# A change to a kernel

A Trainium2 kernel in Tile. Each change is traced through the code before it is run; then its result is given, and at the end why.

## The inputs

From the reference program:

~~~python
kernel_name = 'mk_conv_seq_d4_conv_nhwc64_59bde8'
~~~

The reference program's inputs, by name, type and shape:

~~~text
x: float32 [4, 64, 64, 64]
L0_conv_Wq: float32 [64, 64]
L0_conv_bq: float32 [64]
L0_conv_Wk: float32 [64, 64]
L0_conv_bk: float32 [64]
L0_conv_Wv: float32 [64, 64]
L0_conv_bv: float32 [64]
L0_conv_gamma: float32 [1]
L1_conv_w_theta: float32 [64, 8]
L1_conv_w_phi: float32 [64, 8]
L1_conv_w_g: float32 [64, 32]
L1_conv_w_o: float32 [32, 64]
L1_conv_b_o: float32 [64]
L1_conv_u_theta: float32 [8]
L1_conv_u_phi: float32 [8]
L1_conv_u_g: float32 [32]
L1_conv_u_o: float32 [64]
L1_conv_sigma: float32 []
L2_conv_gn_w: float32 [64]
L2_conv_gn_b: float32 [64]
L2_conv_Wq: float32 [64, 64]
L2_conv_bq: float32 [64]
L2_conv_Wk: float32 [64, 64]
L2_conv_bk: float32 [64]
L2_conv_Wv: float32 [64, 64]
L2_conv_bv: float32 [64]
L2_conv_Wp: float32 [64, 64]
L2_conv_bp: float32 [64]
L3_conv_gamma: float32 [64]
L3_conv_beta: float32 [64]
L3_conv_wq: float32 [64, 64]
L3_conv_bq: float32 [64]
L3_conv_wk: float32 [64, 64]
L3_conv_bk: float32 [64]
L3_conv_wv: float32 [64, 64]
L3_conv_bv: float32 [64]
L3_conv_wp: float32 [64, 64]
L3_conv_bp: float32 [64]
~~~

## The kernel

This version passes the check below. Parts that the changes do not touch are left out, as marked.

~~~python
from contextlib import ExitStack
import concourse.bass as bass
import concourse.tile as tile
from concourse import mybir
from concourse.bass import ds
from concourse.masks import make_identity
FP = mybir.dt.float32
I32 = mybir.dt.int32
AF = mybir.ActivationFunctionType
ALU = mybir.AluOpType
AX = mybir.AxisListType
PSUM = bass.MemoryType.PSUM
SUM_MIN, SUM_MAX = 1e-25, 1e30
def general_path(tc: tile.TileContext, a: dict, out: bass.AP):
    ctx = ExitStack()
    with ctx:
        nc = tc.nc
        x = a["x"]
        B, H, W, C = x.shape
        N = H * W
        P = 128
        NB = N // P
        CH = 1024
        NCH = N // CH
        const = ctx.enter_context(tc.tile_pool(name="const", bufs=1))
        small = ctx.enter_context(tc.tile_pool(name="small", bufs=4))
        xin_p = ctx.enter_context(tc.tile_pool(name="xin", bufs=2))
        xa_p = ctx.enter_context(tc.tile_pool(name="xa", bufs=2))
        qk_p = ctx.enter_context(tc.tile_pool(name="qk", bufs=1))
        v_p = ctx.enter_context(tc.tile_pool(name="v", bufs=2))
        p_p = ctx.enter_context(tc.tile_pool(name="p", bufs=9))
        pt_p = ctx.enter_context(tc.tile_pool(name="pt", bufs=3))
        o_p = ctx.enter_context(tc.tile_pool(name="o", bufs=2))
        ps_s = ctx.enter_context(tc.tile_pool(name="ps_s", bufs=2, space=PSUM))
        ps_t = ctx.enter_context(tc.tile_pool(name="ps_t", bufs=2, space=PSUM))
        ps_o = ctx.enter_context(tc.tile_pool(name="ps_o", bufs=2, space=PSUM))
        def s_tile():
            return ps_s.tile([P, CH], FP, tag="s", name="s")
        def t_tile():
            return ps_t.tile([P, 512], FP, tag="t", name="t")
        def o_tile():
            return ps_o.tile([P, 512], FP, tag="o", name="o")
        def load_x(b):
            t = xin_p.tile([P, NB, C], FP, tag="xin", name="xin")
            half = NB // 2
            src = x[b].rearrange("h w c -> (h w) c").rearrange("(t p) c -> p t c", p=P)
            nc.sync.dma_start(t[:, :half, :], src[:, :half, :])
            nc.sync.dma_start(t[:, half:, :], src[:, half:, :])
            return t
        xin = load_x(0)
        def ctile(shape, name):
            return const.tile(shape, FP, tag=name, name=name)
        def column(dst, src):
            nc.scalar.dma_start(dst, src.rearrange("(c o) -> c o", o=1))
        def rows(dst, src):
            nc.scalar.dma_start(dst, src.partition_broadcast(dst.shape[0]))
        ident = ctile([P, P], "ident")
        make_identity(nc, ident)
        ones = ctile([C, C], "ones")
        nc.gpsimd.memset(ones, 1.0)
        avg2 = ctile([C, C], "avg2")
        nc.gpsimd.memset(avg2, 1.0 / (2 * N))
        avg3 = ctile([C, 8, C // 8], "avg3")
        nc.gpsimd.memset(avg3, 1.0 / (C // 8 * N))
        for base, mult in ((0, 1), (C // 8 - 1, -1)):
            nc.gpsimd.affine_select(
                out=avg3, in_=avg3, compare_op=ALU.is_ge, fill=0.0, base=base,
                pattern=[[-mult * (C // 8), 8], [0, C // 8]], channel_multiplier=mult,
            )
        avg3 = avg3.rearrange("p g j -> p (g j)")
        def twice(name, src):
            t = ctile([C, 2, C], name)
            for i in range(2):
                nc.scalar.dma_start(t[:, i, :], src)
            return t.rearrange("p i f -> p (i f)")
        def column_twice(name, src):
            t = ctile([P, 1], name)
            for i in range(2):
                column(t[i * C : (i + 1) * C, :], src)
            return t
        wq0, wk0 = twice("wq0", a["L0_conv_Wq"]), twice("wk0", a["L0_conv_Wk"])
        bq0, bk0 = column_twice("bq0", a["L0_conv_bq"]), column_twice("bk0", a["L0_conv_bk"])
# ... lines 83 to 132 left out
            def col(name):
                return ctile([r, 1], f"{name}_{n}")
            def inverse_norm(dst, squares):
                nc.scalar.activation(dst, squares, AF.Sqrt)
                nc.vector.tensor_scalar(dst, dst, 1e-12, None, ALU.add)
                nc.vector.reciprocal(dst, dst)
# ... lines 139 to 162 left out
        wth1, wpg1 = ctile([C, 64], "wth1"), ctile([C, 96], "wpg1")
        nc.gpsimd.memset(wth1, 0.0)
        nc.gpsimd.memset(wpg1, 0.0)
        wo1 = ctile([D2 + 1, C], "wo1")
        nc.scalar.dma_start(wo1[D2 : D2 + 1, :], a["L1_conv_b_o"].rearrange("(o c) -> o c", o=1))
# ... lines 168 to 171 left out
        def scores(dst, q, blk, k, c, kk, step):
            for i in range(2):
                r = slice(i * step, i * step + kk)
                nc.tensor.matmul(
                    dst[:, ds(i * 512, 512)],
                    q[r, ds(blk * P, P)],
                    k[r, ds(c * CH + i * 512, 512)],
                    start=True, stop=True,
                )
        def project(dst, w, rhs, m, evacuate):
            for c in range(NCH):
                s = s_tile()
                for i in range(2):
                    nc.tensor.matmul(
                        s[:m, ds(i * 512, 512)], w, rhs[:, ds(c * CH + i * 512, 512)],
                        start=True, stop=True,
                    )
                evacuate(c, dst, s)
        def biased(bias):
            def evacuate(c, dst, s):
                if c % 2 == 0:
                    nc.vector.tensor_scalar(dst[:, ds(c * CH, CH)], s, bias, None, ALU.add)
                else:
                    nc.scalar.activation(dst[:, ds(c * CH, CH)], s, AF.Identity, bias=bias)
            return evacuate
        def values(v, w, bias, rhs):
            for g in range(NB // 8):
                t = t_tile().rearrange("p (i f) -> p i f", f=C)
                for i in range(8):
                    nc.tensor.matmul(t[:, i, :], rhs[:, ds((g * 8 + i) * P, P)], w, start=True, stop=True)
                nc.vector.tensor_tensor(
                    v[:, g * 8 : g * 8 + 8, 0:C], t, bias.unsqueeze(1).to_broadcast([P, 8, C]), ALU.add
                )
        def attention(q, k, v, kk, step, nch, d, group, finish):
            units = NB * nch
            st = {}
            nms, os, on = {}, {}, {}
            late = {}
            def stage_s(u):
                blk, c = divmod(u, nch)
                if c == 0:
                    nms[blk] = small.tile([P, nch], FP, tag=f"nm{nch}", name="nm")
                s = s_tile()
                scores(s, q, blk, k, c, kk, step)
                return s
            def stage_exp(u, s):
                blk, c = divmod(u, nch)
                nm = nms[blk]
                nc.vector.tensor_reduce(nm[:, c : c + 1], s, AX.X, ALU.max, negate=True)
                p = p_p.tile([P, CH], FP, tag="p", name="p")
                nc.scalar.activation(p, s, AF.Exp, bias=nm[:, c : c + 1])
                return p
            def stage_t(u, p):
                pt = pt_p.tile([P, 8, P], FP, tag="pt", name="pt")
                for h in range(2):
                    t = t_tile().rearrange("p (i f) -> p i f", f=P)
                    for i in range(4):
                        nc.tensor.transpose(t[:, i, :], p[:, ds((4 * h + i) * P, P)], ident)
                    if h == 0:
                        nc.vector.tensor_copy(pt[:, 0:4, :], t)
                    else:
                        nc.scalar.copy(pt[:, 4:8, :], t)
                return pt
            def stage_av(u, pt):
                blk, c = divmod(u, nch)
                if c == 0:
                    os[blk] = o_tile()
# ... lines 239 to 243 left out
                if c == nch - 1:
                    combine(blk, o)
                    g, i = divmod(blk, group)
                    if i == group - 1:
                        late.setdefault(u + 4, []).append(g)
            def combine(blk, o):
                nm = nms.pop(blk)
                del os[blk]
                g, i = divmod(blk, group)
                if i == 0:
                    on[g] = o_p.tile([P, group, d], FP, tag=f"on{d}", name="on")
                if nch == 1:
                    total = o[:, 0, :]
                else:
                    least = small.tile([P, 1], FP, tag="least", name="least")
                    nc.vector.tensor_reduce(least, nm, AX.X, ALU.min)
                    wgt = small.tile([P, nch], FP, tag="wgt", name="wgt")
                    nc.scalar.activation(wgt, nm, AF.Exp, bias=least, scale=-1.0)
                    ow = small.tile([P, nch, d], FP, tag="ow", name="ow")
                    nc.vector.tensor_tensor(
                        ow, o, wgt.unsqueeze(2).to_broadcast([P, nch, d]), ALU.mult
                    )
                    total = small.tile([P, d], FP, tag="total", name="total")
                    nc.vector.tensor_reduce(total, ow.rearrange("p c f -> p f c"), AX.X, ALU.add)
                rz = small.tile([P, 1], FP, tag="rz", name="rz")
                nc.vector.reciprocal(rz, total[:, d - 1 : d])
                nc.vector.tensor_scalar(on[g][:, i, :], total, rz, None, ALU.mult)
            for u in range(units + 6):
                if u < units:
                    s = stage_s(u)
                if 0 <= u - 1 < units:
                    st["pt", u - 1] = stage_t(u - 1, st.pop(("p", u - 1)))
                if u < units:
                    st["p", u] = stage_exp(u, s)
                if 0 <= u - 2 < units:
                    stage_av(u - 2, st.pop(("pt", u - 2)))
                for g in late.pop(u - 2, ()):
                    finish(g, on.pop(g))
            assert not late and not on
        def transposed(o, d, name):
            t = t_tile()
            for i in range(4):
                nc.tensor.transpose(t[:d, ds(i * P, P)], o[:, i, :], ident)
            oT = o_p.tile([d, 512], FP, tag=name, name=name)
            nc.scalar.copy(oT, t[:d, :])
            return oT
        def big(name):
            return qk_p.tile([P, N], FP, tag=name, name=name)
        def xa(name):
            return xa_p.tile([C, N], FP, tag="xa", name=name)
        def layer0(xin):
            xT = xa("x0")
            for g in range(NB // 4):
                t = t_tile()
                for i in range(4):
                    nc.tensor.transpose(t[:C, ds(i * P, P)], xin[:, g * 4 + i, :], ident)
                (nc.vector.tensor_copy if g % 2 else nc.scalar.copy)(xT[:, ds(g * 512, 512)], t[:C, :])
            q, k = big("q"), big("k")
            project(q, wq0, xT, P, biased(bq0))
            project(k, wk0, xT, P, biased(bk0))
            v = v_p.tile([P, NB, C + 1], FP, tag="v", name="v0")
            values(v, wv0, bv0, xT)
            acc = [o_tile(), o_tile(), t_tile(), t_tile()]
            LAG = 6
            ps, vs, nms, zs = {}, {}, {}, {}
            for u in range(NB * NCH + LAG):
                if u < NB * NCH:
                    i, c = divmod(u, NCH)
                    if c == 0:
                        nms[i] = small.tile([P, NCH], FP, tag="nm0", name="nm0")
                        zs[i] = small.tile([P, NCH], FP, tag="z0", name="z0")
# ... lines 315 to 318 left out
                    p = ps[u] = p_p.tile([P, CH], FP, tag="p", name="p")
                    nc.scalar.activation(p, s, AF.Exp, bias=nm[:, c : c + 1], accum_out=z[:, c : c + 1])
                    if c == NCH - 1:
                        least = small.tile([P, 1], FP, tag="least", name="least")
                        nc.vector.tensor_reduce(least, nm, AX.X, ALU.min)
                        wgt = small.tile([P, NCH], FP, tag="wgt", name="wgt")
                        nc.scalar.activation(wgt, nm, AF.Exp, bias=least, scale=-1.0)
                        nc.vector.tensor_tensor(z, z, wgt, ALU.mult)
                        rz = small.tile([P, 1], FP, tag="rz", name="rz")
                        nc.vector.tensor_reduce(rz, z, AX.X, ALU.add)
                        nc.vector.reciprocal(rz, rz)
                        nc.vector.tensor_scalar(wgt, wgt, rz, None, ALU.mult)
                        vs[i] = o_p.tile([P, NCH, C], FP, tag="vs", name="vs")
                        nc.gpsimd.tensor_tensor(
                            vs[i],
                            v[:, i, 0:C].unsqueeze(1).to_broadcast([P, NCH, C]),
                            wgt.unsqueeze(2).to_broadcast([P, NCH, C]),
                            ALU.mult,
                        )
                        del nms[i], zs[i]
                if u >= LAG:
                    i, c = divmod(u - LAG, NCH)
                    p = ps.pop(u - LAG)
                    for h in range(2):
                        nc.tensor.matmul(
                            acc[c][h * C : (h + 1) * C, :], vs[i][:, c, :], p[:, ds(h * 512, 512)],
                            start=(i == 0), stop=(i == NB - 1),
                        )
            x1 = xa("x1")
            for c in range(NCH):
                for h in range(2):
                    cols = ds(c * CH + h * 512, 512)
                    nc.vector.scalar_tensor_tensor(
                        x1[:, cols], acc[c][h * C : (h + 1) * C, :], gamma0, xT[:, cols], ALU.mult, ALU.add
                    )
            return x1
        def layer1(x1):
            q, k = big("q"), big("k")
            def plain(c, dst, s):
                (nc.vector.tensor_copy if c % 2 else nc.scalar.copy)(dst[:64, ds(c * CH, CH)], s[:64, :])
            def pooled(c, dst, s):
                nc.vector.tensor_reduce(
                    dst[:96, ds(c * (CH // 4), CH // 4)].rearrange("p (a b) -> p a b", b=W // 2),
                    s[:96, :].rearrange("p (a i b j) -> p a b i j", i=2, b=W // 2, j=2),
                    AX.XY, ALU.max,
                )
            project(q, wth1, x1, 64, plain)
            project(k, wpg1, x1, 96, pooled)
            M = N // 4
            g = v_p.tile([P, M // P, D2 + 1], FP, tag="g", name="g1")
            nc.gpsimd.memset(g[:, :, D2 : D2 + 1], 1.0)
            t = t_tile().rearrange("p (i f) -> p i f", f=D2)
            for i in range(M // P):
# ... lines 372 to 374 left out
            def finish(i, o):
                oT = transposed(o, D2 + 1, "oT1")
                cols = ds(i * 512, 512)
                t = t_tile()
                nc.tensor.matmul(t[:C, :], wo1, oT, start=True, stop=True)
                nc.vector.scalar_tensor_tensor(
                    x2[:, cols], t[:C, :], sigma1, x1[:, cols], ALU.mult, ALU.add
                )
            attention(q, k, g, D8, 32, 1, D2 + 1, 4, finish)
            return x2
        def inverse_deviation(dst, var, eps):
            nc.vector.tensor_scalar(dst, var, eps, None, ALU.add)
            nc.scalar.activation(dst, dst, AF.Sqrt)
            nc.vector.reciprocal(dst, dst)
        def layer2(x2):
            G = C // 2
            xc, sq = big("q"), big("k")
            grouped = lambda ap: ap.rearrange("p (g r) -> p g r", g=G)
            stat = small.tile([C, G], FP, tag="stat2", name="stat2")
            mean = small.tile([C, G], FP, tag="mean2", name="mean2")
# ... lines 395 to 398 left out
            nc.vector.tensor_tensor(
                grouped(xc[:C, :]), grouped(x2),
                mean.unsqueeze(2).to_broadcast([C, G, N // G]), ALU.subtract,
            )
            nc.scalar.activation(sq[:C, :], xc[:C, :], AF.Square)
            stat = small.tile([C, G], FP, tag="stat2", name="stat2")
# ... lines 405 to 407 left out
            rstd = small.tile([C, G], FP, tag="rstd2", name="rstd2")
            inverse_deviation(rstd, t[:C, :G], 1e-5)
            fac = small.tile([C, C], FP, tag="fac2", name="fac2")
            nc.vector.tensor_tensor(
                fac.rearrange("p (g j) -> p g j", j=2), gw2.rearrange("p (g j) -> p g j", j=2),
                rstd.unsqueeze(2).to_broadcast([C, G, 2]), ALU.mult,
            )
            xn = xa("xn2").rearrange("p (h c) -> p h c", c=H)
            xnc = xn.rearrange("p h c -> p c h")
            nc.vector.tensor_tensor(
                xnc, xc[:C, :].rearrange("p (c h) -> p c h", h=W),
                fac.unsqueeze(2).to_broadcast([C, H, W]), ALU.mult,
            )
            nc.vector.tensor_tensor(xn, xn, gb2.unsqueeze(1).to_broadcast([C, W, H]), ALU.add)
            q, k = big("q"), big("k")
            v = v_p.tile([P, NB, H + 1], FP, tag="v", name="v2")
            nc.gpsimd.memset(v[:, :, H : H + 1], 1.0)
            for g in range(W // 4):
                t = t_tile().rearrange("p (h i f) -> p h i f", h=4, i=2)
# ... lines 427 to 432 left out
                for i, dst in enumerate((q, k)):
                    nc.vector.tensor_tensor(
                        dst[:, ds(g * 4 * C, 4 * C)].rearrange("p (h f) -> p h f", f=C), t[:, :, i, :],
                        bqk2[:, i, :].unsqueeze(1).to_broadcast([P, 4, C]), ALU.add,
                    )
            xe = xn.rearrange("p (t r) c -> p r t c", r=2)
            for g in range(NB // 8):
                t = t_tile()
                for r in range(2):
                    nc.tensor.matmul(
                        t[r * C : (r + 1) * C, :], wv2, xe[:, r, 8 * g : 8 * g + 8, :], start=True, stop=True
                    )
                nc.scalar.activation(
                    v[:, 8 * g : 8 * g + 8, 0:H], t.rearrange("p (t c) -> p t c", c=H), AF.Identity, bias=bv2
                )
            x3 = xa("x3")
            view = lambda ap: ap.rearrange("p (c t r) -> p r t c", c=H, r=2)
            x2v, x3v = view(x2), view(x3)
            def finish(g, o):
                for r in range(2):
                    t = t_tile()
                    rr = slice(r * C, (r + 1) * C)
                    nc.tensor.matmul(t[:C, :], wp2[rr, :], o[rr, :, 0:H], start=True, stop=True)
                    nc.vector.scalar_tensor_tensor(
                        x3v[:, r, 8 * g : 8 * g + 8, :], t[:C, :].rearrange("p (t c) -> p t c", c=H), bp2,
                        x2v[:, r, 8 * g : 8 * g + 8, :], ALU.add, ALU.add,
                    )
            attention(q, k, v, H, H, NCH, H + 1, 8, finish)
            return x3
        def layer3(x3, dst):
            h, sq = xa("h3"), big("k")
            stat = small.tile([C, 1], FP, tag="stat3", name="stat3")
            nc.vector.tensor_reduce(stat, x3, AX.X, ALU.add)
            t = t_tile()
            nc.tensor.matmul(t[:C, 0:1], avg3, stat, start=True, stop=True)
            mean = small.tile([C, 1], FP, tag="mean3", name="mean3")
            nc.vector.tensor_copy(mean, t[:C, 0:1])
            nc.vector.tensor_scalar(h, x3, mean, None, ALU.subtract)
            stat = small.tile([C, 1], FP, tag="stat3", name="stat3")
            nc.scalar.activation(sq[:C, :], h, AF.Square, accum_out=stat)
            t = t_tile()
            nc.tensor.matmul(t[:C, 0:1], avg3, stat, start=True, stop=True)
            fac = small.tile([C, 1], FP, tag="fac3", name="fac3")
            inverse_deviation(fac, t[:C, 0:1], 1e-3)
            nc.vector.tensor_tensor(fac, fac, g3, ALU.mult)
            nc.vector.tensor_scalar(h, h, fac, b3, ALU.mult, ALU.add)
            q, k = big("q"), big("k")
            project(q, wq3, h, P, biased(bq3))
            project(k, wk3, h, P, biased(bk3))
            v = v_p.tile([P, NB, C + 1], FP, tag="v", name="v3")
            nc.gpsimd.memset(v[:, :, C : C + 1], 1.0)
            values(v, wv3, bv3, h)
            def finish(g, o):
                oT = transposed(o, C + 1, "oT3")
                t = t_tile().rearrange("p (i f) -> p i f", f=C)
                for i in range(4):
                    nc.tensor.matmul(t[:, i, :], oT[:, ds(i * P, P)], wp3, start=True, stop=False)
                    nc.tensor.matmul(
                        t[:, i, :], h[:, ds((g * 4 + i) * P, P)], ident[:C, :C], start=False, stop=True
                    )
                y = o_p.tile([P, 4, C], FP, tag="y", name="y")
                nc.vector.tensor_copy(y, t[:, 0:4, :])
                nc.sync.dma_start(dst[:, g * 4 : g * 4 + 4, :], y)
            attention(q, k, v, C, C, NCH, C + 1, 4, finish)
        nc.vector.tensor_scalar(wq3, wq3, 0.125, None, ALU.mult)
        nc.vector.tensor_scalar(bq3, bq3, 0.125, None, ALU.mult)
        for b in range(B):
            here = xin
            if b + 1 < B:
                xin = load_x(b + 1)
            dst = out[b].rearrange("h w c -> (h w) c").rearrange("(t p) c -> p t c", p=P)
            layer3(layer2(layer1(layer0(here))), dst)
def fast_path(tc: tile.TileContext, a: dict, out: bass.AP, bad):
    nc = tc.nc
    x = a["x"]
    B, H, W, C = x.shape
    N = H * W
    P = 128
    W2 = W // 2
    S = N // 2
    NC = S // 512
    NB = N // P
    D8, D2 = C // 8, C // 2
    ctx = ExitStack()
    pool = lambda name, bufs, **kw: ctx.enter_context(tc.tile_pool(name=name, bufs=bufs, **kw))
    const, small = pool("const", 1), pool("small", 4)
    xin_p, xa_p, qk_p, v_p = pool("xin", 2), pool("xa", 3), pool("qk", 1), pool("v", 2)
    p_p, z_p, o_p = pool("p", 10), pool("z", 2), pool("o", 2)
    ps_s, ps_a = pool("ps_s", 2, space=PSUM), pool("ps_a", 4, space=PSUM)
    def s_tile():
        return ps_s.tile([P, 1024], FP, tag="s", name="s")
    def a_tile(name):
        return ps_a.tile([P, 512], FP, tag="a", name=name)
    def tokens(ap):
        return ap.rearrange("(k r) (i w) c -> r w k i c", r=4, i=2)
    def load_x(b):
        t = xin_p.tile([P, NB // 2, 2, C], FP, tag="xin", name="xin")
        src = tokens(x[b])
        for r in range(4):
            for i in range(2):
                nc.sync.dma_start(t[r * W2 : (r + 1) * W2, :, i, :], src[r, :, :, i, :])
        return t
    def ctile(shape, name):
        return const.tile(shape, FP, tag=name, name=name)
    load = nc.scalar.dma_start
    def column(name, src, reps=2):
        t = ctile([P, 1], name)
        n = P // reps
        for i in range(reps):
            load(t[i * n : (i + 1) * n, :], src.rearrange("(c o) -> c o", o=1))
        return t
    def rows(dst, src):
        load(dst, src.partition_broadcast(dst.shape[0]))
    def diagonal(name, src):
        t = ctile([P, P], name)
        nc.gpsimd.memset(t, 0.0)
        for i in range(2):
            load(t[i * C : (i + 1) * C, i * C : (i + 1) * C], src)
        return t
    def fourfold(name, src):
        t = ctile([P, P], name)
        for i in range(2):
            for j in range(2):
                load(t[i * C : (i + 1) * C, j * C : (j + 1) * C], src)
        return t
    xin = load_x(0)
    ident = ctile([P, P], "ident")
    make_identity(nc, ident)
    ones = ctile([P, P], "ones")
    nc.gpsimd.memset(ones, 1.0)
    ok = ctile([P, 512], "ok")
    nc.gpsimd.memset(ok, 1.0)
    wq0, wk0, wv0 = fourfold("wq0", a["L0_conv_Wq"]), diagonal("wk0", a["L0_conv_Wk"]), diagonal("wv0", a["L0_conv_Wv"])
    bq0, bk0 = column("bq0", a["L0_conv_bq"]), column("bk0", a["L0_conv_bk"])
    bv0 = ctile([P, C], "bv0")
    rows(bv0, a["L0_conv_bv"])
    gamma0 = ctile([P, 1], "gamma0")
    rows(gamma0, a["L0_conv_gamma"])
    avg2 = ctile([P, P], "avg2")
    nc.gpsimd.memset(avg2, 1.0 / (2 * N))
    avg16 = ctile([P, 16, D8], "avg16")
    nc.gpsimd.memset(avg16, 1.0 / (D8 * N))
    for base, mult in ((0, 1), (D8 - 1, -1)):
        nc.gpsimd.affine_select(
            out=avg16, in_=avg16, compare_op=ALU.is_ge, fill=0.0, base=base,
            pattern=[[-mult * D8, 16], [0, D8]], channel_multiplier=mult,
        )
    avg3 = ctile([P, 2, 8, D8], "avg3")
    for i in range(2):
        nc.gpsimd.tensor_tensor(avg3[:, i, :, :], avg16[:, 0:8, :], avg16[:, 8:16, :], ALU.add)
    avg3 = avg3.rearrange("p i g j -> p (i g j)")
    sigma1 = ctile([P, 1], "sigma1")
    rows(sigma1, a["L1_conv_sigma"])
    bo1 = column("bo1", a["L1_conv_b_o"])
    nc.vector.tensor_tensor(bo1, bo1, sigma1, ALU.mult)
    gw2, gb2 = ctile([P, C], "gw2"), ctile([P, C], "gb2")
    rows(gw2, a["L2_conv_gn_w"])
    rows(gb2, a["L2_conv_gn_b"])
    bq2, bk2 = ctile([P, C], "bq2"), ctile([P, C], "bk2")
    rows(bq2, a["L2_conv_bq"])
    rows(bk2, a["L2_conv_bk"])
    nc.vector.tensor_scalar(bq2, bq2, 0.125, None, ALU.mult)
    bv2, bp2 = column("bv2", a["L2_conv_bv"]), column("bp2", a["L2_conv_bp"])
    wq3, wk3, wv3 = diagonal("wq3", a["L3_conv_wq"]), fourfold("wk3", a["L3_conv_wk"]), diagonal("wv3", a["L3_conv_wv"])
    wp3 = diagonal("wp3", a["L3_conv_wp"])
    bq3, bk3, bp3 = column("bq3", a["L3_conv_bq"]), column("bk3", a["L3_conv_bk"]), column("bp3", a["L3_conv_bp"])
    bv3 = ctile([P, C], "bv3")
    rows(bv3, a["L3_conv_bv"])
    g3, b3 = column("g3", a["L3_conv_gamma"]), column("b3", a["L3_conv_beta"])
# ... lines 602 to 622 left out
        def col(name):
            return ctile([P, 1], f"{name}_{n}")
        def inverse_norm(dst, squares):
            nc.scalar.activation(dst, squares, AF.Sqrt)
            nc.vector.tensor_scalar(dst, dst, 1e-12, None, ALU.add)
            nc.vector.reciprocal(dst, dst)
# ... lines 629 to 651 left out
        for dst, part, cols in dsts:
# ... lines 653 to 655 left out
    for t in (wth1, wpg1, *wo1):
        nc.gpsimd.memset(t, 0.0)
    every = slice(0, P)
    half = lambda i: slice(i * C, (i + 1) * C)
    quarter = lambda q: slice(q * 32, q * 32 + 32)
    spectral("theta", [(wth1[half(q % 2), q * 32 : q * 32 + D8], half(q % 2), slice(0, D8)) for q in range(4)])
    spectral("phi", [(wpg1[:, q * 32 : q * 32 + D8], every, slice(0, D8)) for q in range(4)])
    spectral("g", [(wpg1[:, q * 32 + D8 : q * 32 + 2 * D8], every, slice(q * D8, q * D8 + D8)) for q in range(4)])
    spectral(
        "o",
        [(wo1[q // 2][quarter(q), half(q % 2)], quarter(q), slice(0, C)) for q in range(4)],
        factor=sigma1,
    )
    def evacuate(i, dst, src, bias=None):
        if i % 2:
            if bias is None:
                nc.vector.tensor_copy(dst, src)
            else:
                nc.vector.tensor_scalar(dst, src, bias, None, ALU.add)
        elif bias is None:
            nc.scalar.copy(dst, src)
        else:
            nc.scalar.activation(dst, src, AF.Identity, bias=bias)
    def chunk(c):
        return ds(c * 512, 512)
    def project_stacked(dst, w, rhs, bias, odd):
        for j in range(NC // 2):
            s = s_tile()
            for i in range(2):
                nc.tensor.matmul(s[:, chunk(i)], w, rhs[:, chunk(2 * j + i)], start=True, stop=True)
            evacuate(j + odd, dst[:, ds(j * 1024, 1024)], s, bias)
    def project_twice(dst, w, rhs, bias, odd):
        for c in range(NC):
            s = s_tile()
            for i in range(2):
                nc.tensor.matmul(s[:, chunk(i)], w[half(i), :], rhs[half(i), chunk(c)], start=True, stop=True)
            evacuate(c + odd, dst[:, :, chunk(c)], s.rearrange("p (i f) -> p i f", i=2), bias)
    def values(v, w, rhs, bias):
        for g in range(2):
            s = s_tile()
            for k in range(8):
                nc.tensor.matmul(s[:, ds(k * P, P)], rhs[:, ds((g * 8 + k) * P, P)], w, start=True, stop=True)
            nc.vector.tensor_tensor(
                v[:, g * 16 : g * 16 + 16, :], s.rearrange("p (k f) -> p k f", f=C),
                bias.unsqueeze(1).to_broadcast([P, 16, C]), ALU.add,
            )
    def in_range(r, width):
        o, t = ok[:, 0:width], o_p.tile([P, 512], FP, tag="holds", name="holds")[:, 0:width]
        for bound, holds in ((1.0 / SUM_MAX, ALU.is_ge), (1.0 / SUM_MIN, ALU.is_le)):
            nc.gpsimd.tensor_scalar(t, r, bound, None, holds)
            nc.gpsimd.tensor_tensor(o, o, t, ALU.mult)
    def xa(name):
        return xa_p.tile([P, S], FP, tag="xa", name=name)
    def twofold(name):
        return qk_p.tile([P, 2, S], FP, tag=name, name=name)
    def pipeline(n, lag, first, then, hooks):
        for u in range(0, n + lag, 2):
            for i in (u, u + 1):
                if i < n:
                    first(i)
            for i in (u - lag, u - lag + 1):
                if 0 <= i < n:
                    then(i)
                    for f in hooks.pop(i, ()):
                        f()
        for u in sorted(hooks):
            for f in hooks[u]:
                f()
    def layer0(xin):
        xT = xa("x0")
        for g in range(NC):
            t = a_tile("t")
            for i in range(4):
                nc.tensor.transpose(t[:, ds(i * P, P)], xin[:, g * 4 + i, :, :].rearrange("p i c -> p (i c)"), ident)
            evacuate(g, xT[:, chunk(g)], t)
        q, k = twofold("q"), qk_p.tile([P, S], FP, tag="ks", name="k")
        project_twice(q, wq0, xT, bq0, 0)
        project_stacked(k, wk0, xT, bk0, 0)
        v = v_p.tile([P, NB, C], FP, tag="v", name="v")
        values(v, wv0, xT, bv0)
        acc = [a_tile("acc") for _ in range(NC)]
        rz = z_p.tile([P, NB], FP, tag="rz", name="rz")
        ps, vs, zs = {}, {}, {}
        def first(u):
            m, c = divmod(u, NC)
            if c == 0:
                zs[m] = small.tile([P, NC], FP, tag="z0", name="z0")
            s = s_tile()
            for i in range(2):
                nc.tensor.matmul(
                    s[:, chunk(i)], q[half(i), m % 2, ds(m // 2 * P, P)], k[half(i), chunk(c)],
                    start=True, stop=True,
                )
            p = ps[u] = p_p.tile([P, 1024], FP, tag="p", name="p")
            nc.scalar.activation(p, s, AF.Exp, accum_out=zs[m][:, c : c + 1])
            if c == NC - 1:
                z = small.tile([P, 1], FP, tag="zsum", name="zsum")
                nc.vector.tensor_reduce(z, zs.pop(m), AX.X, ALU.add)
                nc.vector.reciprocal(rz[:, m : m + 1], z)
                vs[m] = o_p.tile([P, C], FP, tag="vs", name="vs")
                nc.vector.tensor_scalar(vs[m], v[:, m, :], rz[:, m : m + 1], None, ALU.mult)
        def then(u):
            m, c = divmod(u, NC)
            p = ps.pop(u)
            for i in range(2):
                nc.tensor.matmul(
                    acc[c][half(i), :], vs[m], p[:, chunk(i)], start=(m == 0), stop=(m == NB - 1)
                )
        pipeline(NB * NC, 6, first, then, {})
        in_range(rz, NB)
        x1 = xa("x1")
        for c in range(NC):
            nc.vector.scalar_tensor_tensor(x1[:, chunk(c)], acc[c], gamma0, xT[:, chunk(c)], ALU.mult, ALU.add)
        return x1
    def layer1(x1):
        th = qk_p.tile([P, S], FP, tag="ks", name="th")
        project_stacked(th, wth1, x1, None, 0)
        M = N // 4
        pg = qk_p.tile([P, M], FP, tag="pg", name="pg")
        for c in range(NC):
            s = s_tile()
            for i in range(2):
                nc.tensor.matmul(s[:, chunk(i)], wpg1[half(i), :], x1[half(i), chunk(c)], start=True, stop=True)
            nc.vector.tensor_reduce(
                pg[:, ds(c * 256, 256)].rearrange("p (a b) -> p a b", b=16),
                s.rearrange("p (a i b j) -> p a b i j", i=2, b=16, j=2), AX.XY, ALU.max,
            )
        g = v_p.tile([P, M // P, 4, D8], FP, tag="g", name="g")
        s = s_tile()
        for k in range(M // P):
            nc.tensor.transpose(s[:, ds(k * P, P)], pg[:, ds(k * P, P)], ident)
        nc.vector.tensor_copy(g, s.rearrange("p (k q f) -> p k q f", q=4, f=32)[:, :, :, D8 : 2 * D8])
        x2 = xa("x2")
        NK = M // P
        ps, accs, zaccs = {}, {}, {}
        def first(u):
            j, k = divmod(u // 2, NK)
            e = u % 2
            s = s_tile()
            for i in range(2):
                r = slice((2 * e + i) * 32, (2 * e + i) * 32 + D8)
                nc.tensor.matmul(s[:, chunk(i)], pg[r, ds(k * P, P)], th[r, chunk(2 * j + e)], start=True, stop=True)
            p = ps[u] = p_p.tile([P, 1024], FP, tag="p", name="p")
            nc.scalar.activation(p, s, AF.Exp)
            if k == 0:
                if e == 0:
                    zaccs[j] = z_p.tile([P, 2, 1024], FP, tag="zacc", name="zacc")
                nc.vector.tensor_copy(zaccs[j][:, e, :], p)
            else:
                nc.vector.tensor_tensor(zaccs[j][:, e, :], zaccs[j][:, e, :], p, ALU.add)
        def then(u):
            j, k = divmod(u // 2, NK)
            e = u % 2
            if k == 0 and e == 0:
                accs[j] = a_tile("acc")
            p = ps.pop(u)
            for i in range(2):
                nc.tensor.matmul(
                    accs[j][quarter(2 * e + i), :], g[:, k, :, :].rearrange("p q f -> p (q f)"), p[:, chunk(i)],
                    start=(k == 0), stop=(k == NK - 1),
                )
        def finish(j):
            z = a_tile("zt")
            for q in range(4):
                nc.tensor.matmul(
                    z[quarter(q), :], ones[:, 0:32], zaccs[j][:, q // 2, chunk(q % 2)], start=True, stop=True
                )
            r = o_p.tile([P, 512], FP, tag="r", name="r")
            nc.vector.reciprocal(r, z)
            in_range(r, 512)
            o = o_p.tile([P, 512], FP, tag="o", name="o")
            nc.vector.tensor_tensor(o, accs.pop(j), r, ALU.mult)
            for e in range(2):
                t = a_tile("t")
                nc.tensor.matmul(t, wo1[e], o, start=True, stop=True)
                c = chunk(2 * j + e)
                nc.vector.scalar_tensor_tensor(x2[:, c], t, bo1, x1[:, c], ALU.add, ALU.add)
        pipeline(4 * NK, 2, first, then, {2 * NK - 1 + 4: [lambda: finish(0)], 4 * NK: [lambda: finish(1)]})
        return x2
    def attention(q, k, v, finish):
        ps, accs, zaccs = {}, {}, {}
        def first(u):
            c, j = divmod(u, NB)
            s = s_tile()
            for i in range(2):
                for e in range(2):
                    nc.tensor.matmul(
                        s[half(e), chunk(i)], k[half(i), j % 2, ds(j // 2 * P + e * C, C)], q(i, c),
                        start=True, stop=True,
                    )
            p = ps[u] = p_p.tile([P, 1024], FP, tag="p", name="p")
            nc.scalar.activation(p, s, AF.Exp)
            if j == 0:
                zaccs[c] = z_p.tile([P, 1024], FP, tag="zacc", name="zacc")
                nc.vector.tensor_copy(zaccs[c], p)
            else:
                nc.vector.tensor_tensor(zaccs[c], zaccs[c], p, ALU.add)
        def then(u):
            c, j = divmod(u, NB)
            if j == 0:
                accs[c] = [a_tile("acc") for _ in range(2)]
            p = ps.pop(u)
            for e in range(2):
                for i in range(2):
                    nc.tensor.matmul(
                        accs[c][e][half(i), :], v[half(e), j, :], p[half(e), chunk(i)],
                        start=(j == 0), stop=(j == NB - 1),
                    )
        def normalise(c):
            z = s_tile()[:, 0:512]
            for i in range(2):
                nc.tensor.matmul(z[half(i), :], ones[:, 0:C], zaccs[c][:, chunk(i)], start=True, stop=True)
            r = o_p.tile([P, 512], FP, tag="r", name="r")
            nc.vector.reciprocal(r, z)
            in_range(r, 512)
            o = o_p.tile([P, 512], FP, tag="o", name="o")
            acc = accs.pop(c)
            nc.scalar.copy(o, acc[0])
            nc.vector.tensor_tensor(o, o, acc[1], ALU.add)
            nc.vector.tensor_tensor(o, o, r, ALU.mult)
            hold[c] = o
        hold = {}
        hooks = {}
        for c in range(NC):
            end = c * NB + NB - 1
            hooks.setdefault(end + 2, []).append(lambda c=c: normalise(c))
            for d, f in enumerate(finish):
                hooks.setdefault(end + 4 + 2 * d, []).append(lambda c=c, f=f: f(c, hold))
        pipeline(NC * NB, 2, first, then, hooks)
    def inverse_deviation(dst, var, eps):
        nc.vector.tensor_scalar(dst, var, eps, None, ALU.add)
        nc.scalar.activation(dst, dst, AF.Sqrt)
        nc.vector.reciprocal(dst, dst)
    def layer2(x2):
        G = H // 2
        xc, sq = xa("xc"), qk_p.tile([P, S], FP, tag="ks", name="sq")
        grouped = lambda ap: ap.rearrange("p (g r) -> p g r", g=G)
        small_tile = lambda name: small.tile([P, G], FP, tag=name, name=name)
# ... lines 894 to 898 left out
        nc.vector.tensor_tensor(
            grouped(xc), grouped(x2), mean.unsqueeze(2).to_broadcast([P, G, S // G]), ALU.subtract
        )
        nc.scalar.activation(sq, xc, AF.Square)
# ... lines 903 to 908 left out
        fac = small.tile([P, G, 2], FP, tag="fac2", name="fac2")
        nc.vector.tensor_tensor(
            fac, gw2.rearrange("p (g j) -> p g j", j=2), rstd.unsqueeze(2).to_broadcast([P, G, 2]), ALU.mult
        )
        xn = xa("xn").rearrange("p (w h) -> p w h", h=H)
        nc.vector.tensor_tensor(
            xn.rearrange("p w h -> p h w"), xc.rearrange("p (h w) -> p h w", w=W2),
            fac.rearrange("p g j -> p (g j)").unsqueeze(2).to_broadcast([P, H, W2]), ALU.mult,
        )
        nc.vector.tensor_tensor(xn, xn, gb2.unsqueeze(1).to_broadcast([P, W2, H]), ALU.add)
        q, k = twofold("q"), twofold("k")
        for g in range(W2 // 4):
            s = s_tile().rearrange("p (i w j f) -> p i w j f", i=2, w=4, j=2)
            for w in range(4):
                for i in range(2):
                    for d in range(2):
                        nc.tensor.matmul(
                            s[half(d), i, w, :, :].rearrange("p j f -> p (j f)"),
                            xn[half(i), 4 * g + w, :], wqk2[half(i), :], start=True, stop=True,
                        )
            for j, (dst, bias) in enumerate(((q, bq2), (k, bk2))):
                for i in range(2):
                    nc.vector.tensor_tensor(
                        dst[:, i, ds(g * 256, 256)].rearrange("p (w f) -> p w f", f=C), s[:, i, :, j, :],
                        bias.unsqueeze(1).to_broadcast([P, 4, C]), ALU.add,
                    )
        v = v_p.tile([P, NB // 2, 2, H], FP, tag="v", name="v")
        xe = xn.rearrange("p (t e) h -> p e t h", e=2)
        for g in range(2):
            s = s_tile()
            for i in range(2):
                for e in range(2):
                    nc.tensor.matmul(
                        s[half(e), chunk(i)], wv2[half(i), :], xe[half(i), e, 8 * g : 8 * g + 8, :],
                        start=True, stop=True,
                    )
# ... lines 945 to 951 left out
        def turn(c, hold):
            o = hold.pop(c)
            t = a_tile("t")
            for i in range(4):
                nc.tensor.transpose(t[:, ds(i * P, P)], o[:, ds(i * P, P)], ident)
            hold[c] = oT = o_p.tile([P, 4, 2, H], FP, tag="oT", name="oT")
            nc.scalar.copy(oT, t.rearrange("p (t i h) -> p t i h", t=4, i=2))
        def last(c, hold):
            oT = hold.pop(c)
            for e in range(2):
                t = a_tile("t")
                for i in range(2):
                    nc.tensor.matmul(t[half(i), 0:256], wp2[half(e), :], oT[half(e), :, i, :], start=True, stop=True)
                nc.vector.scalar_tensor_tensor(
                    x3v[:, e, 4 * c : 4 * c + 4, :], t[:, 0:256].rearrange("p (t h) -> p t h", h=H), bp2,
                    x2v[:, e, 4 * c : 4 * c + 4, :], ALU.add, ALU.add,
                )
        attention(
            lambda i, c: q[half(i), i, chunk(c)], k, v.rearrange("p t i h -> p (t i) h"), [turn, last]
        )
        return x3
    def layer3(x3, dst):
        h, sq = xa("h3"), qk_p.tile([P, S], FP, tag="ks", name="sq")
        col = lambda name: small.tile([P, 1], FP, tag=name, name=name)
# ... lines 976 to 989 left out
        q, k = qk_p.tile([P, S], FP, tag="ks", name="q"), twofold("k")
        project_stacked(q, wq3, h, bq3, 0)
        project_twice(k, wk3, h, bk3, 0)
        v = v_p.tile([P, NB, C], FP, tag="v", name="v")
        values(v, wv3, h, bv3)
        def project(c, hold):
            o = hold.pop(c)
            t = a_tile("t")
            nc.tensor.matmul(t, wp3, o, start=True, stop=True)
            hold[c] = y = o_p.tile([P, 512], FP, tag="y", name="y")
            nc.vector.scalar_tensor_tensor(y, t, bp3, h[:, chunk(c)], ALU.add, ALU.add)
        def store(c, hold):
            y = hold.pop(c)
            t = a_tile("t")
            for i in range(4):
                nc.tensor.transpose(t[:, ds(i * P, P)], y[:, ds(i * P, P)], ident)
            yT = o_p.tile([P, 4, 2, C], FP, tag="yT", name="yT")
            nc.scalar.copy(yT, t.rearrange("p (k i c) -> p k i c", k=4, i=2))
            for r in range(4):
                for i in range(2):
                    nc.sync.dma_start(
                        dst[r, :, 4 * c : 4 * c + 4, i, :], yT[r * W2 : (r + 1) * W2, :, i, :]
                    )
        attention(lambda i, c: q[half(i), chunk(c)], k, v, [project, store])
    for b in range(B):
        here = xin
# ... lines 1016 to 1018 left out
    least = small.tile([P, 1], FP, tag="least", name="least")
# ... lines 1020 to 1025 left out
def conv_seq_kernel(tc: tile.TileContext, a: dict, out: bass.AP):
    nc = tc.nc
    with tc.tile_pool(name="flag", bufs=1) as flag:
        bad = flag.tile([1, 1], I32, name="bad")
        fast_path(tc, a, out, bad)
        n_bad = nc.values_load(bad[0:1, 0:1], min_val=0, max_val=128, skip_runtime_bounds_check_because="it is a count of 128 partitions")
        with tc.If(n_bad > 0):
            general_path(tc, a, out)
_INS = [
# ... lines 1035 to 1042 left out
def kernel(**inputs):
    import numpy as _np
    import concourse.bacc as _bacc
    import concourse.tile as _tile
    from concourse import mybir as _mybir
    from concourse.bass_utils import run_bass_kernel_spmd as _run
    nc = _bacc.Bacc("TRN2", target_bir_lowering=False, num_devices=1)
    arrays, args = {}, {}
    for name in _INS:
# ... lines 1052 to 1055 left out
        args[name] = nc.dram_tensor(
# ... lines 1057 to 1059 left out
    out = nc.dram_tensor("out_0_dram", shape, FP, kind="ExternalOutput").ap()
# ... lines 1061 to 1065 left out
~~~

## The check

Each version is built for the chip and then run in the instruction-level simulator with its race detector on. The run must end, and the outputs must be finite and agree with the reference within bounds. A version can fail by a data race, a semaphore race, a deadlock, NaN or inf, wrong values, a read of memory that it has not written, or a refusal by the build. The simulator fills memory that was never written with NaN and refuses most reads of bytes that still belong to an earlier tile. Tile gives a tile its slot at its first write; tiles of one tag take their slots in the order in which the code first writes them, while other ready work may be reordered; a deadlock over slots is found when the kernel is built. The race detector takes semaphore waits and drains, with what follows from them, as order. Queue order serves between TensorE's matmuls and transposes, except in the row-tile case below; on another engine it does not order a compute instruction's write after an earlier compute instruction's read, whatever the distance. It also counts as data races, when nothing orders them, two engines on one PSUM bank and 32-partition quadrant, reads included; two matmuls from different row tiles of one tiling mode into one bank and quadrant; and two Pool instructions in which different Q7 cores both read or both write the same 16 partitions, the cores being counted from each operand's start partition. A wait on an engine's compute instruction covers its earlier compute instructions. Most reads of SBUF or PSUM bytes last written under another tensor's name are refused, padding included.

## Change 1, to the kernel above

~~~diff
--- before.py
+++ after.py
@@ -1,4 +1,5 @@
 from contextlib import ExitStack
+from itertools import zip_longest
 import concourse.bass as bass
 import concourse.tile as tile
 from concourse import mybir
@@ -517,7 +518,7 @@
     pool = lambda name, bufs, **kw: ctx.enter_context(tc.tile_pool(name=name, bufs=bufs, **kw))
     const, small = pool("const", 1), pool("small", 4)
     xin_p, xa_p, qk_p, v_p = pool("xin", 2), pool("xa", 3), pool("qk", 1), pool("v", 2)
-    p_p, z_p, o_p = pool("p", 10), pool("z", 2), pool("o", 2)
+    p_p, z_p, o_p, vs_p = pool("p", 10), pool("z", 2), pool("o", 2), pool("vs", 4)
     ps_s, ps_a = pool("ps_s", 2, space=PSUM), pool("ps_a", 4, space=PSUM)
     def s_tile():
         return ps_s.tile([P, 1024], FP, tag="s", name="s")
@@ -742,26 +743,38 @@
                 zs[m] = small.tile([P, NC], FP, tag="z0", name="z0")
             s = s_tile()
             for i in range(2):
-                nc.tensor.matmul(
-                    s[:, chunk(i)], q[half(i), m % 2, ds(m // 2 * P, P)], k[half(i), chunk(c)],
-                    start=True, stop=True,
-                )
+                for e in range(2):
+                    nc.tensor.matmul(
+                        s[half(e), chunk(i)], q[half(i), m % 2, ds(m // 2 * P + e * C, C)], k[half(i), chunk(c)],
+                        start=True, stop=True,
+                    )
             p = ps[u] = p_p.tile([P, 1024], FP, tag="p", name="p")
             nc.scalar.activation(p, s, AF.Exp, accum_out=zs[m][:, c : c + 1])
             if c == NC - 1:
                 z = small.tile([P, 1], FP, tag="zsum", name="zsum")
                 nc.vector.tensor_reduce(z, zs.pop(m), AX.X, ALU.add)
                 nc.vector.reciprocal(rz[:, m : m + 1], z)
-                vs[m] = o_p.tile([P, C], FP, tag="vs", name="vs")
+                vs[m] = vs_p.tile([P, C], FP, tag="vs", name="vs")
                 nc.vector.tensor_scalar(vs[m], v[:, m, :], rz[:, m : m + 1], None, ALU.mult)
-        def then(u):
-            m, c = divmod(u, NC)
-            p = ps.pop(u)
-            for i in range(2):
-                nc.tensor.matmul(
-                    acc[c][half(i), :], vs[m], p[:, chunk(i)], start=(m == 0), stop=(m == NB - 1)
-                )
-        pipeline(NB * NC, 6, first, then, {})
+        def add(t, e):
+            m = 2 * t // NC
+            for c in (2 * t % NC, 2 * t % NC + 1):
+                p = ps[2 * t + c % 2]
+                for i in range(2):
+                    nc.tensor.matmul(
+                        acc[c][half(i), :], vs[m][half(e), :], p[half(e), chunk(i)],
+                        start=(m == 0 and e == 0), stop=(m == NB - 1 and e == 1),
+                    )
+                    yield
+        pairs = NB * NC // 2
+        for t in range(pairs + 4):
+            if t < pairs:
+                first(2 * t)
+                first(2 * t + 1)
+            lower = add(t - 3, 0) if 0 <= t - 3 < pairs else ()
+            upper = add(t - 4, 1) if 0 <= t - 4 < pairs else ()
+            for _ in zip_longest(lower, upper):
+                pass
         in_range(rz, NB)
         x1 = xa("x1")
         for c in range(NC):
~~~

### Trace

1. The diff, hunk by hunk.
- Hunk 1 imports `zip_longest`.
- Hunk 2 adds the SBUF pool `vs_p` with 4 bufs. The `vs` tile is [128, 64] fp32, 256 B per partition per slot.
- Hunk 3a splits each score matmul of layer0's `first` into four: output `s[half(e), chunk(i)]`, stationary `q[half(i), m % 2, ds(m // 2 * P + e * C, C)]`, moving `k[half(i), chunk(c)]`. It touches PSUM tag "s".
- Hunk 3b moves `vs[m]` from `o_p` to `vs_p`.
- Hunk 3c replaces `then` and `pipeline(NB * NC, 6, ...)` with the generator `add(t, e)` and a loop that interleaves `add(t - 3, 0)` with `add(t - 4, 1)`. It touches `acc[0..3]` (tag "a"), tag "p" (10 slots), tag "vs", and the start and stop flags.

2. Sizes. From `half` with P = 128, C = 64. From `r * W2 : (r + 1) * W2` for r in 0..3 over 128 partitions, W2 = 32 and W = 64. `values` fills 2 × 16 = 32 blocks of `v`, so NB = 32, N = 4096, S = 2048, NC = 4. Then `pairs = 32 * 4 // 2 = 64`, and t runs from 0 to 67.

3. Score matmuls. Do two row tiles meet in one bank? `s` is [128, 1024] fp32, which is two banks. `chunk(i)` picks the bank and `half(i)` picks the row tile, so bank 0 sees only rows 0-63 and bank 1 only rows 64-127. `half(e)` picks output partitions 0-63 or 64-127, the column tile. `start=True` clears bits only on the quadrants written. The last stationary slice, at m = 31 and e = 1, is columns 1984..2048, inside S. Output partition e·64 + j gets query column m//2·128 + e·64 + j, the same values as before. Each bank has one row tile, which closes this.

4. Indexing of `add`. For t = 0: m = 0, c in (0, 1), `ps[0]`, `ps[1]`. For t = 1: m = 0, c in (2, 3), `ps[2 + 0]`, `ps[2 + 1]`. For t = 31: m = 15, c in (2, 3), units 62 and 63, and divmod(62, 4) = (15, 2). For t = 63: m = 31, units 126 and 127. All agree with `first`. `vs[m]` is written in unit 4m + 3, at loop trip 2m + 1, and first read by `add(2m, 0)` at trip 2m + 3, so the write comes first.

5. Operands. `vs[m][half(e), :]` is [64, 64] and `p[half(e), chunk(i)]` is [64, 512]. Both start at partition 64e, so e is the row tile. The output `acc[c][half(i), :]` is 64 partitions × 512 fp32, one bank, column tile i. The contraction over 128 partitions becomes two halves summed into the same output. The operands are legal for TensorE.

6. Slots for "p". Unit u is last read by `add(u // 2, 1)` at trip u // 2 + 4. At trip t, `first` writes pair t before `upper` reads pair t − 4, so pairs t − 4..t are live, 10 tiles against 10 slots. At trip 5, unit 10 needs the slot of unit 0, whose last reader was issued at trip 4. That reader needs nothing from trip 5. The dictionary `ps` is no longer popped, which only keeps Python references; release follows the last accessor. No slot cycle forms.

7. Slots for "vs". `vs[m]` lives from trip 2m + 1 to `add(2m + 1, 1)` at trip 2m + 5. `vs[m + 2]` is written in trip 2m + 5 before that reader is issued, so three tiles are live. Four slots cover it. The pool adds 1 KiB and the tag leaving `o_p` in this path frees 512 B, so growth is small.

8. Accumulation flags. For c in (0, 1): `add(0, 0)` at trip 3 carries start, and `add(0, 1)` follows at trip 4. For c in (2, 3): `add(1, 0)` at trip 4 carries start, and `add(1, 1)` follows at trip 5. Each start covers one bank × two quadrants, and i = 0 and i = 1 use different quadrants. The last writes are `add(62, 1)` at trip 66 and `add(63, 1)` at trip 67, both with stop. With matmuls in program order, the sums are right.

9. Banks of `acc` within one trip. `lower` uses pair t − 3 and `upper` pair t − 4, of opposite parity. At trip 4, lower (rows 0-63) writes `acc[2]`, `acc[3]` and upper (rows 64-127) writes `acc[0]`, `acc[1]`. Neighbouring matmuls go to different PSUM tiles, so there is no conflict inside a trip.

10. Banks of `acc` across trips. At trip 3, `add(0, 0)` writes `acc[0][half(0), :]` from row tile 0. At trip 4, `add(0, 1)` writes the same `acc[0][half(0), :]` from row tile 64. Both are 64×64 tiles, so the tiling mode is the same, and so are the bank and quadrants 0-1. The Trainium skill, in "PSUM — Partial Sum Buffer", states that different row tiles may not access one bank at the same time, that software must synchronise them, and that such a pair raises the collision error. The check says queue order does not serve across row tiles. Tile gives two TensorE instructions queue order only. What else could order this pair?

11. Indirect order through waits. A TensorE instruction of trip 4 would have to wait on something that itself follows trip 3's `add` matmuls.
- `first(8)` waits for an "s" slot, released by the Exp of unit 6; `first(9)` waits on the Exp of unit 7. Those Exps waited on the score matmuls of units 6 and 7, which were issued in trip 3 before the `add` matmuls. The covered prefix ends before `add(0, 0)`.
- The "p" slot does not help at this point: units 0..9 take fresh slots in the first batch.
- The operands `ps[0]` and `vs[0]` were produced in trips 0 and 1.
No wait covers `add(0, 0)` before `add(0, 1)` is issued.

12. A middle trip, t = 20. `upper` is `add(16, 1)` on `acc[0]`, `acc[1]`, which `add(16, 0)` wrote at trip 19. The trip 20 score matmuls wait on the Exps of units 38 and 39. Those Exps waited for the "p" slots of units 28 and 29, last read by `add(14, 1)` in trip 18. That covers TensorE up to trip 18's adds and trip 19's scores, not trip 19's adds. A cover would need the scheduler to move trip 19's adds ahead of the scores of unit 39. At trips 64 to 67 there is no `first` at all: `add(63, 0)` at trip 66 and `add(63, 1)` at trip 67 write `acc[2]`, `acc[3]` with no new operand and no cross-engine wait between them. The gap is open there whatever the ordering of `first`.

13. The old `then` contracted over all 128 partitions in one matmul, so `acc` had a single row tile. `attention` keeps row tiles apart with `accs[c] = [a_tile("acc") for _ in range(2)]`, indexed by e. The new code has neither arrangement. The reads of `acc[c]` by `scalar_tensor_tensor` after the loop are cross-engine and get Tile's semaphores. The left-out lines of the general path's layer0 are not touched.

14. Weighing. Indices, slots, flags and space hold, so the build should succeed and the arithmetic would be right. One fault stands: matmuls from row tiles 0 and 64 accumulate into the same bank and quadrants of `acc[c]` one trip apart, with only queue order between them. It is expected first at `add(0, 1)` in trip 4 of the first batch. The forecast is a reported data race on a PSUM bank.

Verdict before the run: it fails with a data race (chance of passing: 17 in 100).

### Result

The version failed with a data race.

~~~text
PsumBankConflict: PSUM bank conflict (core 0): PE WRITE(acc_459) and the earlier PE WRITE(acc_459) both use PSUM bank 7, partitions 0-31, and nothing orders them: the earlier instruction is PE instruction #89 and engine PE is only synchronized with PE instructions through #88. PSUM collision: two Tensor Engine matmuls from different row tiles (stationary operands at SBUF partitions 0 and 64, tiling mode 64x64) write the same PSUM bank quadrant (partitions 0-63 and 0-63) without ordering. The PE array runs different row tiles of one tiling mode concurrently; on trn2 this is NRT error 1004 (PSUM_COLLISION) at 4 or more fp32 columns per matmul and silently wrong sums at 1-2 columns.
Prior Instruction I-532 :  PE Matmult wait:S[DVE_49]>=97 out=[dt.float32@acc_459_set:[[512, 64], [1, 512]]] in=[dt.float32@p_470_set:[[1024, 64], [1, 512]], dt.float32@vs_496_set:[[64, 64], [1, 64]]] start_tensor_calc=True stop_tensor_calc=False tile_size=(64, 64) tile_position=(0, 0) 
Current Instruction I-552 :  PE Matmult out=[dt.float32@acc_459_set:[[512, 64], [1, 512]]] in=[dt.float32@p_470_set+65536:[[1024, 64], [1, 512]], dt.float32@vs_496_set+4096:[[64, 64], [1, 64]]] start_tensor_calc=False stop_tensor_calc=False tile_size=(64, 64) tile_position=(64, 0) 
~~~

## Trying a fix

Step 10 found it: I-532 (`add(0, 0)`, position (0, 0), PE #89) and I-552 (`add(0, 1)`, position (64, 0)) share bank 7 of `acc_459`; waits cover #88. Eight accumulator banks beside the scores' four cannot fit, so here each switch gets a cross-engine round trip, both directions.

~~~diff
--- before.py
+++ after.py
@@ -767,4 +767,6 @@
                     )
                     yield
+                seen = small.tile([P, 1], FP, tag="seen", name="seen")
+                nc.vector.tensor_copy(seen, acc[c][:, 0:1])
         pairs = NB * NC // 2
         for t in range(pairs + 4):
~~~

The copy overlaps both halves of `acc[c]`, so it waits for their matmuls, and the next row tile's writes wait for the copy. Every switch is covered, the tail trips included, while lower and upper still interleave on different banks. Four one-column slots add little space and no slot cycle. What remains is a refusal of reading an open accumulation group, or removal of the unread copy; both seem unlikely. Chance of passing: 80 in 100.

The patched version stopped with an error in the simulator.

~~~text
RuntimeError: Attempt to read from psum tensor acc_459 but that data is in the middle of an accumulation group. 
~~~

### A second try, on top of the first

The first cause stands, but the patch fell short: its copy read `acc[c][:, 0:1]` after each turn, whereas the flags close a group only at `m == NB - 1 and e == 1`. The simulator refuses to read `acc_459` inside an open group. The refusal stopped the run, so it does not show whether the order held. The order can instead come from bytes other than the accumulators. Every `add` matmul reads `vs`, so `vs` can carry it: held in one tile of four places, it can be copied onto itself at the end of each trip. That write must wait for the trip's matmuls, which read `vs`; the next trip's matmuls read what the copy wrote and must wait for it. The values stay the same.

~~~diff
--- before.py
+++ after.py
@@ -519,5 +519,5 @@
     const, small = pool("const", 1), pool("small", 4)
     xin_p, xa_p, qk_p, v_p = pool("xin", 2), pool("xa", 3), pool("qk", 1), pool("v", 2)
-    p_p, z_p, o_p, vs_p = pool("p", 10), pool("z", 2), pool("o", 2), pool("vs", 4)
+    p_p, z_p, o_p, vs_p = pool("p", 10), pool("z", 2), pool("o", 2), pool("vs", 1)
     ps_s, ps_a = pool("ps_s", 2, space=PSUM), pool("ps_a", 4, space=PSUM)
     def s_tile():
@@ -737,5 +737,7 @@
         acc = [a_tile("acc") for _ in range(NC)]
         rz = z_p.tile([P, NB], FP, tag="rz", name="rz")
-        ps, vs, zs = {}, {}, {}
+        ps, zs = {}, {}
+        vs = vs_p.tile([P, 4, C], FP, tag="vs", name="vs")
+        nc.gpsimd.memset(vs, 0.0)
         def first(u):
             m, c = divmod(u, NC)
@@ -755,6 +757,5 @@
                 nc.vector.tensor_reduce(z, zs.pop(m), AX.X, ALU.add)
                 nc.vector.reciprocal(rz[:, m : m + 1], z)
-                vs[m] = vs_p.tile([P, C], FP, tag="vs", name="vs")
-                nc.vector.tensor_scalar(vs[m], v[:, m, :], rz[:, m : m + 1], None, ALU.mult)
+                nc.vector.tensor_scalar(vs[:, m % 4, :], v[:, m, :], rz[:, m : m + 1], None, ALU.mult)
         def add(t, e):
             m = 2 * t // NC
@@ -763,10 +764,8 @@
                 for i in range(2):
                     nc.tensor.matmul(
-                        acc[c][half(i), :], vs[m][half(e), :], p[half(e), chunk(i)],
+                        acc[c][half(i), :], vs[half(e), m % 4, :], p[half(e), chunk(i)],
                         start=(m == 0 and e == 0), stop=(m == NB - 1 and e == 1),
                     )
                     yield
-                seen = small.tile([P, 1], FP, tag="seen", name="seen")
-                nc.vector.tensor_copy(seen, acc[c][:, 0:1])
         pairs = NB * NC // 2
         for t in range(pairs + 4):
@@ -778,4 +777,5 @@
             for _ in zip_longest(lower, upper):
                 pass
+            nc.vector.tensor_copy(vs, vs)
         in_range(rz, NB)
         x1 = xa("x1")
~~~

No open group is read now. Each copy follows one trip's matmuls and precedes the next trip's, also in the tail without scores; within a trip the two row tiles keep to different banks. Three places are live at most, so four suffice, and the tile takes 1 KiB as the four slots did. The memset covers places not yet written. The risk left is the exact self-copy, or a later fault that both stops hid. Chance of passing: 85 in 100.

The patched version passed the check.

The run confirms that the self-copy of `vs` satisfies the check, values included; the patched version was not run on a chip. The patch cures the fault: each trip's `add` matmuls must finish before the next trip's start. It gives up overlap between those trips but keeps the interleaving within one. The copies after trips 0 to 2 and after the last trip order nothing that is needed.

## Why change 1 failed

The Trainium skill, "PSUM — Partial Sum Buffer", gives the rule: matmuls from different row tiles of one tiling mode may not write one bank and quadrant without synchronisation. The original `then` contracted all 128 partitions in one row tile.

On a chip an overlap at 512 columns would raise error 1004. The code puts 3 + 8 + 1 = 12 matmuls between this pair, so whether they overlap in time is not settled (not run).

The trace in hindsight. Steps 10 and 11 decided it, and both hold.

Step 1 miscounts against the diff: hunk 3a splits each score matmul into two, not four, so that a unit goes from two score matmuls to four. The finding does not depend on it.

The failing run settles that the build succeeds, as steps 6 and 7 expected. The gap at trips 66 and 67 in step 12 is the same fault; the failing run reports only the first pair, and the patched version orders the later ones too. The failing run did not confirm the sums of step 8; the patched version, which keeps the same flags, agrees with the reference.

To carry over. When matmuls from different row tiles of one tiling mode write one PSUM bank, as when a 128-partition contraction is split into halves, list every such pair on the same bank and quadrant, across loop trips as well as within one. Each pair needs an order made by semaphore waits or a drain, or else separate PSUM banks or quadrants, or a single row tile, since queue order and distance do not count. The simulator refuses a read of an open accumulation group, so a chain of waits that would need such a read can run through other bytes instead, such as an operand.
